# A change to a kernel

A Trainium2 kernel in raw Bass for eight cores. Each change is traced through the code before it is run; then its result is given, and at the end why.

## The inputs

From the reference program:

~~~python
kernel_name = 'mk_cond_resid_d2_seqx_r8_f7ff6c'
~~~

The reference program's inputs, by name, type and shape, before any split over the cores:

~~~text
x: float32 [128, 32, 512]
itok_B_78_3631: int32 [128]
itok_B_2_6: int32 [128]
L0_cond_log_dt: float32 [32]
L0_cond_C: float32 [32, 64, 2]
L0_cond_log_A_real: float32 [32, 64]
L0_cond_A_imag: float32 [32, 64]
L0_cond_D: float32 [32]
L1_cond_W_gate: float32 [1376, 512]
L1_cond_W_up: float32 [1376, 512]
L1_cond_W_down: float32 [512, 1376]
L1_cond_A_gate: float32 [1, 16, 16, 512]
L1_cond_B_gate: float32 [1, 16, 1376, 16]
L1_cond_A_up: float32 [1, 16, 16, 512]
L1_cond_B_up: float32 [1, 16, 1376, 16]
L1_cond_A_down: float32 [1, 16, 16, 1376]
L1_cond_B_down: float32 [1, 16, 512, 16]
~~~

## The kernel

This version passes the check below. Parts that the changes do not touch are left out, as marked.

~~~python
from contextlib import ExitStack
import concourse.bass as bass
from concourse import mybir
F32 = mybir.dt.float32
F16 = mybir.dt.float16
I32 = mybir.dt.int32
ALU = mybir.AluOpType
ACT = mybir.ActivationFunctionType
P = 128
CORES = 8
NB_ALL, NH, NL = 128, 32, 512
NB = NB_ALL // CORES
TOK = NB * NH
NST = 64
FF = 1376
R = 16
NAD = 16
KL = NL // P
FT = (FF + P - 1) // P
G4 = 4
NGRP = NB // G4
GT = G4 * NH
NPAIR = NB // 2
PT = 2 * NH
CA, CC = 16, 32
NE = CA + CC
CHUNK = 64
KZ = 2 * CHUNK + NL
# ... lines 29 to 34 stand in the diff
Y_SCALE = S_K * S_X
O_SCALE = S_ACT * S_W
assert S_T * S_W == 0.5 * G_SCALE and S_T2 * S_W == 0.5 * O_SCALE
# ... lines 38 to 42 left out
TURN = 6.283185
# ... lines 44 to 53 left out
NRAW, NGU = 3, 4
# ... lines 55 to 60 left out
C_LPOS = C_LAG + NE
C_TMASK = C_LPOS + XCOL
C_HPI = C_TMASK + GT
C_BIAS2 = C_HPI + 1
C_SIGN = C_BIAS2 + 1
C_QUARTER = C_SIGN + 1
# ... lines 67 to 73 stand in the diff
BANKS = ((0, 1), (2, 3), (6, 7), (5, 4))
# ... lines 75 to 80 stand in the diff
        def sb(name, shape, dt):
            return ctx.enter_context(nc.sbuf_tensor(name, shape, dt))
        def sem(name):
            return ctx.enter_context(nc.semaphore(name))
        kd = nc.dram_tensor("kd", [NHG * 2, KZ * HG], F16, kind="Internal").ap()
        small_sb = sb("small_sb", [P, N_SMALL], F32)
        ints_sb = sb("ints_sb", [P, N_INT], I32)
        idx = sb("idx", [P, NIDX], I32)
# ... lines 89 to 117 stand in the diff
        sg = early[:, o1:o1 + 4 * TOK].bitcast(F32).rearrange("p (s n) -> p s n", s=2)
# ... lines 119 to 129 stand in the diff
        kt0 = [0]
        A_RAW = 2 * 2 * NL
        def table(n):
            kt0[0] += HG * n
            assert kt0[0] <= NPAIR * FF - A_RAW
# ... lines 135 to 138 left out
        a_rows = kt[:, NPAIR * FF - A_RAW:].rearrange("p (i n) -> p i n", i=2)
# ... lines 140 to 150 left out
        lpos = small_sb[:, C_LPOS:C_TMASK]
# ... lines 152 to 157 left out
        eye = small_sb[:, C_ID:C_ID + P]
# ... lines 159 to 167 left out
        def term(x4, o, i):
            return x4[:, (2 * o + i) * NH:(2 * o + i + 1) * NH]
        ps = ctx.enter_context(nc.psum_tensor("ps", [P, 8, 512], F32))
        K_BANK = (0, 1, 2, 3)
        Y_BANK = (6, 4, 6, 4)
# ... lines 173 to 182 stand in the diff
        s_gb = [sem(f"b_in{i}") for i in range(2)]
        s_idx, s_zero, s_issued = sem("idx_ready"), sem("zeros_ready"), sem("gather_issued")
        s_v, s_a = sem("vector_step"), sem("trig_ready")
        s_mag, s_exp = sem("decay_exponents_ready"), sem("decays_ready")
        s_theta, s_fac2 = sem("angles_ready"), sem("second_factors_ready")
        s_k, s_kh, s_kl = [sem(n) for n in ("kernels_summed", "kernel_high", "kernel_low")]
        s_kz = sem("kernel_zeros_stored")
        s_kw = [sem(f"kernel_stored{i}") for i in range(NHG)]
        s_strip = [sem(f"strips_in{i}") for i in range(NHG)]
        s_xrh, s_xrs, s_xrc = [sem(n) for n in ("xr_high", "xr_scaled", "xr_copied")]
        s_xrl, s_xrd = sem("xr_low"), sem("last_xr_low")
        s_y, s_ym, s_x1, s_xh, s_xl = [sem(n) for n in ("conv_done", "conv_masked", "x1_ready", "x1_high", "x1_low")]
        s_yl, s_ys = sem("conv_low_copied"), sem("conv_parts_summed")
        s_wh, s_wl = sem("w_high"), sem("w_low")
        s_at, s_ah, s_al = [sem(n) for n in ("a_turned", "a_high", "a_low")]
# ... lines 198 to 204 stand in the diff
        s_gu, s_sg, s_af = [sem(n) for n in ("gate_up_done", "silu_done", "gated_done")]
        s_acth, s_actl = sem("act_high"), sem("act_low")
        s_t2, s_t2f, s_t2h, s_t2l = [sem(n) for n in ("t2_summed", "t2_masked", "t2_high", "t2_low")]
        s_d, s_o, s_out = [sem(n) for n in ("down_done", "out_ready", "out_stored")]
        N_SMALL_DMA = 2
        B_PACKS = (3 * 4, 2 * 4)
        def fsize(m):
            return min(P, FF - m * P)
# ... lines 213 to 215 left out
        def split_views(i):
            p = ORDER[i]
            c, n = PIECES[p]
            if p < FT:
                return wgu[:, p % NGU, 0, 0:n], wgu[:, p % NGU, 1, 0:n]
            return wd[:, 0, c - WD0:c - WD0 + n], wd[:, 1, c - WD0:c - WD0 + n]
# ... lines 222 to 228 stand in the diff
        def a_part(e, i, half):
            return a_hl[:, e, 2 * half:2 * half + 2, 2 * i:2 * i + 2].rearrange("p k q g b r -> p k (q g b r)")
# ... lines 231 to 239 stand in the diff
        def strip_load(eng, g, e):
            src = bass.AP(kd.tensor, (g * 2 + e) * KZ * HG, [[HG, CHUNK], [1, STRIP * HG]])
            eng.dma_start(strips[g][e * CHUNK:(e + 1) * CHUNK].rearrange("p n h -> p (n h)"),
                          src).then_inc(s_strip[g], 16)
        block = ctx.enter_context(nc.Block())
        V = {}
        @block.vector
        def _(dve):
            v = nc.vector
            at = V
            def op(name, ins):
                at[name] = len(at) + 1
                ins.then_inc(s_v, 1)
            def after(name):
                dve.wait_ge(s_v, at[name])
            def bc(x, m):
                return x.unsqueeze(2).to_broadcast([x.shape[0], x.shape[1], m])
            stt, ts, tt = v.scalar_tensor_tensor, v.tensor_scalar, v.tensor_tensor
            between = [
                ("a_im", lambda: ts(term(a4, 0, 1), a_im, 1.0, None, ALU.mult)),
                ("minus_a_im", lambda: ts(term(a4, 1, 0), a_im, -1.0, None, ALU.mult)),
                ("c01", lambda: ts(term(c4, 0, 1), c_b, -2.0, None, ALU.mult)),
                ("c10", lambda: ts(term(c4, 1, 0), c_b, -2.0, None, ALU.mult)),
                ("a_im2", lambda: tt(u3, a_im, a_im, ALU.mult)),
# ... lines 264 to 274 stand in the diff
                    if name == "c00":
                        dve.wait_ge(s_small, 16 * N_SMALL_DMA)
                    if name in needs:
                        after(needs[name])
                    op(name, emit())
            dve.wait_ge(s_par, 16)
# ... lines 281 to 417 left out
            def xr_copy(q):
# ... lines 419 to 422 left out
                heads = slice(q * HG, (q + 1) * HG)
                v.tensor_copy(xr_hl[CHUNK:P, :, heads].rearrange("p e h n -> p e (h n)"),
                              xr_hl[0:CHUNK, :, heads].rearrange("p e h n -> p e (h n)")).then_inc(s_xrc, 1)
            def xr_low(q):
                dve.wait_ge(s_xrh, q + 1)
                heads = slice(q * HG, (q + 1) * HG)
                v.scalar_tensor_tensor(xr_l[0:CHUNK, heads].rearrange("p h n -> p (h n)"),
                                       xr_raw[:, q * XR // NHG:(q + 1) * XR // NHG], S_X,
                                       xr_h[0:CHUNK, heads].rearrange("p h n -> p (h n)"),
                                       ALU.mult, ALU.subtract).then_inc(s_xrd, 1)
# ... lines 433 to 444 left out
            def w_low(i):
                hi, lo = split_views(i)
                dve.wait_ge(s_wh, i + 1)
                v.scalar_tensor_tensor(lo, raw_view(i), S_W, hi, ALU.mult, ALU.subtract).then_inc(s_wl, 1)
            def b_low(i, half):
                cols = slice(half * FF, (half + 1) * FF)
                dve.wait_ge(s_bh, i + 1)
                v.scalar_tensor_tensor(b_dense[:, i, 1, cols], b_raw[i][:, cols], S_W, b_dense[:, i, 0, cols],
                                       ALU.mult, ALU.subtract).then_inc(s_bl, 1)
# ... lines 454 to 459 left out
            def a_low(i):
                for half in range(2):
                    dve.wait_ge(s_ah, 2 * i + half + 1)
                    v.scalar_tensor_tensor(a_part(1, i, half), turned_a(i, half), S_W, a_part(0, i, half), ALU.mult,
# ... lines 464 to 491 stand in the diff
            x1_low(0)
            w_low(1)
            conv_add(1)
# ... lines 495 to 513 left out
            masked(T_BANK, S_T / G_SCALE, s_ta, s_tf)
            pair_b_low(2)
            dve.wait_ge(s_th, 1)
# ... lines 517 to 530 stand in the diff
            done = EARLY
            for m in range(FT):
                rows = slice(0, fsize(m))
# ... lines 534 to 537 left out
                v.scalar_tensor_tensor(af[rows, m % 2], ps[rows, BANKS[m % len(BANKS)][1], :], S_ACT / G_SCALE,
                                       sg[rows, m % 2], ALU.mult, ALU.mult).then_inc(s_af, 1)
                dve.wait_ge(s_acth, m + 1)
                v.tensor_tensor(act[rows, m, 1], af[rows, m % 2], act[rows, m, 0], ALU.subtract).then_inc(s_actl, 1)
# ... lines 542 to 560 stand in the diff
        @block.scalar
        def _(act_e):
            s = nc.scalar
            def xr_high(q):
                raw = xr_raw[:, q * XR // NHG:(q + 1) * XR // NHG]
                act_e.wait_ge(s_xr[q], 16)
                s.activation(xr_h[0:CHUNK, q * HG:(q + 1) * HG].rearrange("p h n -> p (h n)"), raw, ACT.Copy,
                             scale=S_X).then_inc(s_xrh, 1)
            def xr_scaled(q):
                raw = xr_raw[:, q * XR // NHG:(q + 1) * XR // NHG]
                act_e.wait_ge(s_xrh, q + 1)
                s.activation(raw, raw, ACT.Copy, scale=S_X).then_inc(s_xrs, 1)
            def w_high(i):
                hi, _ = split_views(i)
                p = ORDER[i]
                act_e.wait_ge(s_w[i % NRAW], 16 * (i // NRAW + 1))
                if NGU <= p < FT:
                    act_e.wait_ge(s_wu, p - NGU + 1)
                if p == FT:
                    act_e.wait_ge(s_bl, 4)
                s.activation(hi, raw_view(i), ACT.Copy, scale=S_W).then_inc(s_wh, 1)
            def sines(i):
                act_e.wait_ge(s_v, V[f"turn{i}"])
                s.activation(sin_t[i][:, :, FAC1], theta[i][:, :, FAC1], ACT.Sin, scale=-TURN).then_inc(s_a, 1)
                s.activation(sin_t[i][:, :, FAC2], theta[i][:, :, FAC2], ACT.Sin, bias=bias2,
                             scale=-TURN).then_inc(s_a, 1)
                act_e.wait_ge(s_v, V[f"size{i}"])
                s.activation(cos_t[i], turns[i][:, :, FAC1], ACT.Sin, bias=half_pi, scale=-TURN).then_inc(s_a, 1)
            def decays(i):
                act_e.wait_ge(s_mag, i + 1)
                s.activation(mag[i], mag[i], ACT.Exp).then_inc(s_exp, 1)
            def kernel_high(i):
                act_e.wait_ge(s_k, i + 1)
# ... lines 594 to 600 stand in the diff
            act_e.wait_ge(s_v, V["turn_step"])
            s.activation(sin1, th1, ACT.Sin, scale=-TURN).then_inc(s_a, 1)
            s.activation(cos1, ab1, ACT.Sin, bias=half_pi, scale=-TURN).then_inc(s_a, 1)
# ... lines 604 to 610 stand in the diff
            xr_high(2)
            sines(2)
            kernel_high(1)
            sines(3)
            act_e.wait_ge(s_kl, 2)
# ... lines 616 to 620 left out
            act_e.wait_ge(s_kl, 3)
# ... lines 622 to 624 left out
            act_e.wait_ge(s_kl, 4)
            kernel_store(s, 3)
            def b_high(i):
                act_e.wait_ge(s_gb[i], 16)
                s.activation(b_dense[:, i, 0], b_raw[i], ACT.Copy, scale=S_W).then_inc(s_bh, 1)
            def a_high(i):
                act_e.wait_ge(s_at, i + 1)
                for half in range(2):
                    s.activation(a_part(0, i, half), turned_a(i, half), ACT.Copy, scale=S_W).then_inc(s_ah, 1)
            def conv_low(g):
# ... lines 635 to 647 stand in the diff
            act_e.wait_ge(s_xrl, NHG - 1)
            conv_low(1)
            act_e.wait_ge(s_xrd, 1)
# ... lines 651 to 660 left out
            act_e.wait_ge(s_tf, 1)
            s.activation(th[:], tf[:], ACT.Copy).then_inc(s_th, 1)
# ... lines 663 to 670 stand in the diff
                act_e.wait_ge(s_gu, m + 1)
                if m >= 2:
                    act_e.wait_ge(s_af, m - 1)
                s.activation(sg[rows, m % 2], ps[rows, BANKS[m % len(BANKS)][0], :], ACT.Silu,
                             scale=1 / G_SCALE).then_inc(s_sg, 1)
                act_e.wait_ge(s_af, m + 1)
                s.activation(act[rows, m, 0], af[rows, m % 2], ACT.Copy).then_inc(s_acth, 1)
# ... lines 678 to 692 stand in the diff
                    s.activation(bd_hl[:, 0], bd_raw, ACT.Copy, scale=S_W).then_inc(s_bdh, 1)
            act_e.wait_ge(s_t2f, 1)
            s.activation(th[:], tf[:], ACT.Copy).then_inc(s_t2h, 1)
        @block.tensor
        def _(pe):
            mm = nc.tensor.matmul
            def kernel_sum(i):
                pe.wait_ge(s_v, V[f"factors{i}"])
                pe.wait_ge(s_fac2, i + 1)
                for h in range(HG):
                    mm(ps[0:CA, K_BANK[i], h:HG * CC:HG], g1[i][:, h, :], fac2[i][:, h, :],
                       start=(h == 0), stop=False, skip_group_check=True)
                mm(ps[0:CA, K_BANK[i], 0:HG], onehot, d_row[:, i * HG:(i + 1) * HG],
# ... lines 706 to 712 stand in the diff
                pe.wait_ge(s_xrc, g + 1)
                if g == 1:
# ... lines 715 to 718 left out
                for hh in heads:
                    h = g * HG + hh
                    for o in range(-1, 2 * KL - 1):
# ... lines 722 to 734 stand in the diff
                f = fsize(m)
                pe.wait_ge(s_wl, split_count(m))
                if m >= len(BANKS):
                    pe.wait_ge(s_af, m - len(BANKS) + 1)
# ... lines 739 to 749 stand in the diff
            def early_gate_up(m, hg):
                heads = slice(hg * HG, (hg + 1) * HG)
# ... lines 752 to 762 stand in the diff
                    last.then_inc(s_wu, 1)
            def pairs_ready(blk):
                pe.wait_ge(s_pk[blk], 16 * B_PACKS[blk])
                if blk:
                    pe.wait_ge(s_pkl, 4)
            def lora_up(m, pairs=range(NPAIR)):
# ... lines 769 to 776 stand in the diff
                pe.wait_ge(s_ga[i], 16)
                if i == 0:
                    pe.wait_ge(s_small, 16 * N_SMALL_DMA)
                else:
                    pe.wait_ge(s_kl, 2)
                for c in range(2 * KL):
                    k, g = c // 2, c % 2
                    bank = ps[:, A_BANK[i] + k // 2, :].rearrange("p (k q g n) -> p k q g n", k=2, q=2, g=2)
                    last = mm(bank[:, k % 2, :, g],
                              a_rows[:, i, g * NL + k * P:g * NL + (k + 1) * P], eye,
                              start=(c % 4 == 0), stop=(c % 4 == 3), skip_group_check=True)
                last.then_inc(s_at, 1)
# ... lines 789 to 801 left out
            for m, hg in ((0, 2), (1, 2), (2, 0), (2, 1), (2, 2), (0, 3), (1, 3)):
                early_gate_up(m, hg)
            pe.wait_ge(s_xl, NHG)
# ... lines 805 to 813 stand in the diff
            gate_up(NEARLY, range(1))
            pe.wait_ge(s_tm, 12)
            pairs_ready(0)
            for m in range(NEARLY):
                lora_up(m, range(NPAIR // 2))
            gate_up(NEARLY, range(1, 2), PASSES[:-1])
            pairs_ready(1)
            lora_up(0, range(NPAIR // 2, NPAIR))
            gate_up(NEARLY, range(1, 2), PASSES[-1:])
# ... lines 823 to 829 stand in the diff
                kf = fsize(m)
# ... lines 831 to 855 stand in the diff
                lora_down_in(m)
            for k in range(2):
                pe.wait_ge(s_af, DOWN_AFTER[k] + 1)
                for m in range(AHEAD):
                    if k == 0:
                        pe.wait_ge(s_wl, split_count(FT + m * NL // WP))
                    down(k, m)
            for m in range(AHEAD, FT):
                pe.wait_ge(s_actl, m + 1)
                lora_down_in(m)
                pe.wait_ge(s_wl, split_count(FT + m * NL // WP))
# ... lines 867 to 879 left out
        def _(sp):
            sp.dma_start(small_sb[:, C_PAR:C_D], small[:, C_PAR:C_D]).then_inc(s_par, 16)
            sp.dma_start(small_sb[:, C_D:], small[:, C_D:]).then_inc(s_small, 16)
            sp.dma_start(ints_sb[:], ints).then_inc(s_small, 16)
# ... lines 884 to 908 left out
            sp.wait_ge(s_kw[NHG - 1], 16)
# ... lines 910 to 914 left out
            def pair_b(blk, jq, copies):
                if late_pair(blk, jq):
                    sp.wait_ge(s_at, 2)
                rows = slice(32 * jq, 32 * jq + 32)
                for r0, e in copies:
                    sp.dma_start(bp[r0:r0 + 32, blk * 4 + jq].rearrange("p g f -> p (g f)"),
                                 b_dense[rows, blk, e, :]).then_inc(s_pk[blk], 16)
            high, low = ((0, 0), (32, 0)), ((64, 1),)
            sp.wait_ge(s_k, NHG)
# ... lines 924 to 934 left out
                w_load(i)
            for k in range(KL - 1):
# ... lines 937 to 943 stand in the diff
            sp.wait_ge(s_out, 16 * (KL + 1))
        @block.gpsimd
        def _(pool):
            g = nc.gpsimd
            g.memset(zrow[:], 0.0).then_inc(s_zero, 1)
# ... lines 949 to 959 stand in the diff
                g.indirect_dma_start(out=dst, out_offset=None, in_=tab,
                                     in_offset=bass.IndirectOffsetOnAxis(ap=idx[:, j:j + 1], axis=0),
                                     engine_sem=s_issued).then_inc(s, 16)
# ... lines 963 to 969 stand in the diff
                                lags.unsqueeze(1).to_broadcast([P, HG, NE]), ALU.mult).then_inc(s_mag, 1)
            def angles(i):
                g.tensor_tensor(theta[i], t_im[:, i * HG:(i + 1) * HG].unsqueeze(2).to_broadcast([P, HG, NE]),
                                lags.unsqueeze(1).to_broadcast([P, HG, NE]), ALU.mult).then_inc(s_theta, 1)
            pool.wait_ge(s_v, V["t_im"])
            angles(0)
            for i in range(NHG):
# ... lines 977 to 983 stand in the diff
                pool.wait_ge(s_a, 2 + 3 * i + 2)
                g.tensor_tensor(fac2[i], mag[i][:, :, FAC2], sin_t[i][:, :, FAC2], ALU.mult).then_inc(s_fac2, 1)
            def xr_low(q):
                raw = xr_raw[:, q * XR // NHG:(q + 1) * XR // NHG]
                gathers_issued()
                pool.wait_ge(s_xrs, q + 1)
                g.tensor_tensor(xr_l[0:CHUNK, q * HG:(q + 1) * HG].rearrange("p h n -> p (h n)"), raw,
                                xr_h[0:CHUNK, q * HG:(q + 1) * HG].rearrange("p h n -> p (h n)"),
                                ALU.subtract).then_inc(s_xrl, 1)
# ... lines 993 to 999 left out
            second_factor(3)
            xr_low(2)
# ... lines 1002 to 1018 stand in the diff
           L1_cond_B_up, L1_cond_A_down, L1_cond_B_down):
    import numpy as np
    import concourse.bacc as bacc
    from concourse.bass_utils import run_bass_kernel_spmd
    def arr(a):
        return np.asarray(a)
# ... lines 1025 to 1029 left out
    wdn = np.zeros((FT * P, NL), np.float32)
    wdn[:FF] = arr(L1_cond_W_down).T
    wall[:, WD0:] = wdn.reshape(FT, P, NL).transpose(1, 0, 2).reshape(P, FT * NL)
# ... lines 1033 to 1041 stand in the diff
    par = [np.broadcast_to(arr(L0_cond_log_dt), (NST, NH)), arr(L0_cond_log_A_real).T, arr(L0_cond_A_imag).T]
    for i, rows in enumerate((slice(0, NST), slice(NST, P))):
        small[rows, C_PAR:C_D] = np.concatenate(par + [c[:, :, i].T, c[:, :, 1 - i].T], axis=1)
    small[:, C_D:C_LAG] = arr(L0_cond_D)
# ... lines 1046 to 1052 stand in the diff
    small[:NST, C_QUARTER] = 0.25
# ... lines 1054 to 1074 stand in the diff
    nc = bacc.Bacc("TRN2", target_bir_lowering=False, num_devices=CORES)
    aps = {k: nc.dram_tensor(k, v.shape, mybir.dt.from_np(v.dtype), kind="ExternalInput").ap()
           for k, v in in_maps[0].items()}
# ... lines 1078 to 1081 stand in the diff
~~~

## The check

Each version is built for the chip and then run in the instruction-level simulator with its race detector on. The run must end, and the outputs must be finite and agree with the reference within bounds. A version can fail by a data race, a semaphore race, a deadlock, NaN or inf, wrong values, a read of memory that it has not written, or a refusal by the build. The simulator fills memory that was never written with NaN and refuses most reads of bytes that still belong to an earlier tile.

## Change 1, to the kernel above

~~~diff
--- before.py
+++ after.py
@@ -29,6 +29,7 @@
 STRIP = KZ - CHUNK
 HG = 8
 NHG = NH // HG
+HQ = HG // 2
 XCOL = KL * NB
 S_K, S_X, S_W, S_T, S_ACT, S_T2 = 256.0, 8.0, 256.0, 4.0, 4.0, 2.0
 G_SCALE = S_X * S_W
@@ -67,7 +68,7 @@
 C_ONE = C_QUARTER + 1
 C_ID = C_ONE + CA
 N_SMALL = C_ID + P
-NIDX = NB + 2 + NGRP
+NIDX = 2 + NGRP
 N_INT = NB + 2 * NIDX
 PASSES = ((0, 0), (1, 0), (0, 1))
 NEARLY = 3
@@ -75,6 +76,8 @@
 WARM = 28
 AHEAD = 8
 DOWN_BANK = (4, 0, 1, 2, 3)
+AD_BEFORE = (5, 6, 7)
+AD_PARTS = ((0, 1), (2, 3), (4, 5), (6, 7), (8, 9), (10,))
 def build(nc, small, ints, xr, xa, wall, a_tab, b_tab, ad_tab, bd_tab, out):
     ctx = ExitStack()
     with ctx:
@@ -89,29 +92,29 @@
         wgu = sb("wgu", [P, NGU, 2, WP], F16)
         wd = sb("wd", [P, 2, FT * NL], F16)
         wraw = sb("wraw", [P, NRAW, WP], F32)
-        x1 = sb("x1", [P, NH, KL, NB], F32)
-        xs = sb("xs", [P, 2, KL, NB, NH], F16)
+        x1 = sb("x1", [P, NHG, 2, KL, HQ, NB], F32)
+        xs = sb("xs", [P, 2, NHG, 2, KL, HQ, NB], F16)
         a_hl = sb("a_hl", [P, 2, KL, NGRP, 2, G4, R], F16)
-        ad_hl = sb("ad_hl", [P, NGRP, FT, 2, G4, R], F16)
+        ad_hl = sb("ad_hl", [P, FT, NGRP, 2, G4, R], F16)
         bp = sb("bp", [P, NPAIR, 2, FF], F16)
         early = sb("early", [P, 2 * NH * 2 * 4 * NB + HG * 2 * STRIP], F16)
         stage = sb("stage", [P, 2 * 2 * 2 * FF], F16)
-        mask = sb("mask", [P, XCOL], F32)
-        y_low = sb("y_low", [P, HG, XCOL], F32)
+        mask = sb("mask", [P, 2, KL, HQ, NB], F32)
         lenf = sb("lenf", [P, NB], F32)
         tf = sb("tf", [P, NGRP, GT], F32)
         th = sb("th", [P, NGRP, GT], F16)
         tl = sb("tl", [P, NGRP, GT], F16)
         tm = sb("tm", [P, 2, NPAIR, PT], F16)
-        zrow = sb("zrow", [P, 2, P], F16)
+        zrow = sb("zrow", [P, P], F16)
         khl = sb("khl", [CA, NHG, 2, CC, HG], F16)
         warm = sb("warm", [NH, 2], F32)
         chain = sb("chain", [P, 62 * NH], F32)
+        y_low = tm[:].rearrange("p g j n -> p (g j n)").bitcast(F32).rearrange("p (n b) -> p n b", b=NB)
         XR = NH * 4 * NB * 2
         xr_hl = early[:, 0:2 * XR].rearrange("p (e h n) -> p e h n", e=2, h=NH)
         xr_h, xr_l = xr_hl[:, 0], xr_hl[:, 1]
         strips2 = early[:, 2 * XR:2 * XR + 2 * HG * STRIP].rearrange("p (s n h) -> p s n h", s=2, h=HG)
-        strips_late = ad_hl[:].rearrange("p q m e b r -> p (q m e b r)")[:, 0:HG * STRIP]
+        strips_late = ad_hl[:].rearrange("p m q e b r -> p (m q e b r)")[:, 0:HG * STRIP]
         strips = [strips2[:, 0], strips2[:, 1], strips_late.rearrange("p (n h) -> p n h", h=HG), strips2[:, 0]]
         act = early[:, 0:2 * FT * TOK].rearrange("p (m e n) -> p m e n", m=FT, e=2)
         o1 = 2 * FT * TOK
@@ -119,11 +122,13 @@
         kd_zeros = tf[0:2 * NHG].rearrange("p q n -> p (q n)").bitcast(F16)[:, 0:(P - 1) * HG]
         xr_raw = stage[0:CHUNK, 0:2 * XR].bitcast(F32)
         b_dense = stage[:, :].rearrange("p (s e f) -> p s e f", s=2, e=2)
-        ad_raw = stage[:, 0:2 * NB * FT * R].bitcast(F32).rearrange("p (b n) -> p b n", b=NB)
-        bd_raw = stage[:, 0:2 * NGRP * NL].bitcast(F32).rearrange("p (q n) -> p q n", q=NGRP)
+        ad_rows = stage[:, 0:4 * FF].bitcast(F32).rearrange("p (i n) -> p i n", i=2)
+        bd_raw = stage[:, 4 * FF:4 * FF + 2 * NGRP * NL].bitcast(F32).rearrange("p (q n) -> p q n", q=NGRP)
         b_raw = [wd[:, e, 0:4 * FF].bitcast(F32) for e in range(2)]
         bd_hl = a_hl[:].rearrange("p e k q g b r -> p (e k q g b r)").rearrange("p (e q n) -> p e q n", e=2, q=NGRP)
-        out_sb = xs[:].rearrange("p e k b h -> p (e k b h)").bitcast(F32)
+        out_sb = xs[:].rearrange("p e g j k h b -> p (e g j k h b)").bitcast(F32)
+        x1_k = x1[:].rearrange("p g j k h b -> p (g j) k (h b)")
+        xs_k = [xs[:, e].rearrange("p g j k h b -> p (g j) k (h b)") for e in range(2)]
         af = early[:, o1 + 4 * TOK:o1 + 8 * TOK].bitcast(F32).rearrange("p (s n) -> p s n", s=2) \
             if o1 + 8 * TOK <= 2 * XR + 2 * HG * STRIP else sb("af", [P, 2, TOK], F32)
         kt = bp[:].rearrange("p j g f -> p (j g f)").bitcast(F32)
@@ -173,10 +178,10 @@
         A_BANK = (4, 0)
         DOWN_AFTER = [max(m for m in range(FT) if DOWN_BANK[k] in BANKS[m % len(BANKS)]) for k in range(2)]
         T_BANK, T2_BANK = 4, 5
-        HALVES = (range(NGRP // 2), range(NGRP // 2, NGRP))
+        HALVES = (slice(0, NHG // 2), slice(NHG // 2, NHG))
         T2_AFTER = max(m for m in range(FT) if T2_BANK in BANKS[m % len(BANKS)])
-        s_par, s_small, s_gad, s_gbd = [sem(n) for n in ("parameters_in", "small_in", "ad_in", "bd_in")]
-        s_ga = [sem(f"a_in{i}") for i in range(2)]
+        s_par, s_small, s_gbd = [sem(n) for n in ("parameters_in", "small_in", "bd_in")]
+        s_ga, s_gad = [[sem(f"{n}_in{i}") for i in range(2)] for n in ("a", "ad")]
         s_xa = [sem(f"x_in{g}") for g in range(NHG)]
         s_xr = [sem(f"xr_in{i}") for i in range(NHG)]
         s_w = [sem(f"w_in{i}") for i in range(NRAW)]
@@ -198,7 +203,7 @@
         s_bh, s_bl = sem("b_high"), sem("b_low")
         s_pkl = sem("b_low_paired")
         s_pk = [sem(f"b_paired{i}") for i in range(2)]
-        s_adh, s_ads, s_adl = [sem(n) for n in ("ad_high", "ad_scaled", "ad_low")]
+        s_adt, s_adh, s_adl = [sem(n) for n in ("ad_turned", "ad_high", "ad_low")]
         s_bdh, s_bdl = sem("bd_high"), sem("bd_low")
         s_ta, s_tf, s_th, s_tl, s_tm = [sem(n) for n in ("t_summed", "t_masked", "t_high", "t_low", "t_paired")]
         s_wu = sem("gate_up_weights_used")
@@ -222,7 +227,7 @@
         def split_count(piece):
             return ORDER.index(piece) + 1
         def conv_sums(g, e):
-            banks = ps[:, Y_BANK[g]:Y_BANK[g] + 2, :].rearrange("p k (h e n) -> p (k h) e n", e=2, n=XCOL)
+            banks = ps[:, Y_BANK[g]:Y_BANK[g] + 2, :].rearrange("p j (n e b) -> p (j n) e b", e=2, b=NB)
             return banks[:, :, e]
         def turned_a(i, half):
             return ps[:, A_BANK[i] + half, :].rearrange("p (k n) -> p k n", k=2)
@@ -231,9 +236,28 @@
         def late_pair(blk, jq):
             return (blk * 4 + jq + 1) * 2 * FF > 2 * (NPAIR * FF - A_RAW)
         def group_x1(g):
-            return x1[:, g * HG:(g + 1) * HG].rearrange("p h k b -> p (h k b)")
-        def group_xs(g, e, k):
-            return xs[:, e, k, :, g * HG:(g + 1) * HG].rearrange("p b h -> p h b")
+            return x1[:, g].rearrange("p j k h b -> p (j k h b)")
+        def group_xs(g, e):
+            return xs[:, e, g].rearrange("p j k h b -> p (j k h b)")
+        def tokens(x):
+            return x.rearrange("p (h b) -> p h b", b=NB)
+        def adapters(x, q):
+            return tokens(x)[:, :, q * G4:(q + 1) * G4]
+        def by_quads(x):
+            return x.rearrange("p (g n) -> p g n", n=HQ * NB)
+        def pair_t(t, ph):
+            return t.rearrange("p (q f) (h b) -> p q f h b", f=2, b=2)[:, :, ph]
+        def pair_cols(t, ph):
+            return t.rearrange("p q (h b) -> p q h b", b=G4)[:, :, :, 2 * ph:2 * ph + 2]
+        def ad_round(i):
+            return range(4 * i, min(4 * i + 4, FT))
+        def ad_bank(m):
+            return BANKS[(AD_BEFORE[m // 4] + 2) % len(BANKS)][m % 4 // 2]
+        def turned_ad(ms):
+            n = len(ms) * P * 2
+            return ps[0:fsize(ms[0]), ad_bank(ms[0]), 0:n].rearrange("p (q n) -> p q n", n=G4 * R)
+        def ad_part(e, ms):
+            return ad_hl[0:fsize(ms[0]), ms[0]:ms[-1] + 1, :, e].rearrange("p m q b r -> p (m q) (b r)")
         def kernel_store(eng, i):
             dst = bass.AP(kd.tensor, (i * 2 * KZ + P - 1) * HG, [[CC * HG, CA], [KZ * HG, 2], [1, CC * HG]])
             eng.dma_start(dst, khl[:, i].rearrange("a e c h -> a e (c h)")).then_inc(s_kw[i], 16)
@@ -264,11 +288,8 @@
                 ("c00", lambda: ts(term(c4, 0, 0), c_a, sign2, None, ALU.mult)),
                 ("lenf", lambda: v.tensor_copy(lenf[:], ints_sb[:, 0:NB])),
                 ("c11", lambda: ts(term(c4, 1, 1), term(c4, 0, 0), -1.0, None, ALU.mult)),
-                ("mask", lambda: tt(mask[:].rearrange("p (k b) -> p k b", k=KL),
-                                    lenf[:].unsqueeze(1).to_broadcast([P, KL, NB]),
-                                    lpos.rearrange("p (k b) -> p k b", k=KL), ALU.is_gt)),
             ]
-            needs = {"c11": "c00", "mask": "lenf"}
+            needs = {"c11": "c00"}
             def fill():
                 if between:
                     name, emit = between.pop(0)
@@ -464,28 +485,31 @@
                                            ALU.subtract).then_inc(s_al, 1)
             def conv_add(g):
                 ym = tf[:].rearrange("p q n -> p (q n)")
-                ym_h = ym.rearrange("p (h n) -> p h n", h=HG)
-                mask_h = mask[:].unsqueeze(1).to_broadcast([P, HG, XCOL])
+                flat_mask = mask[:].rearrange("p j k h b -> p (j k h b)")
                 dve.wait_ge(s_y, g + 1)
                 if g:
                     dve.wait_ge(s_x1, g)
                 dve.wait_ge(s_yl, g + 1)
-                v.scalar_tensor_tensor(ym_h, conv_sums(g, 0), 1 / Y_SCALE, y_low[:], ALU.mult, ALU.add).then_inc(s_ys, 1)
+                v.scalar_tensor_tensor(ym.rearrange("p (n b) -> p n b", b=NB), conv_sums(g, 0), 1 / Y_SCALE, y_low,
+                                       ALU.mult, ALU.add).then_inc(s_ys, 1)
                 dve.wait_ge(s_ys, g + 1)
-                v.tensor_tensor(ym_h, ym_h, mask_h, ALU.mult).then_inc(s_ym, 1)
+                v.tensor_tensor(ym, ym, flat_mask, ALU.mult).then_inc(s_ym, 1)
                 dve.wait_ge(s_ym, g + 1)
                 dve.wait_ge(s_xa[g], 16)
                 v.tensor_tensor(group_x1(g), group_x1(g), ym, ALU.add).then_inc(s_x1, 1)
             def x1_low(g):
                 dve.wait_ge(s_xh, g + 1)
-                for k in range(KL):
-                    last = v.scalar_tensor_tensor(group_xs(g, 1, k), x1[:, g * HG:(g + 1) * HG, k, :], S_X,
-                                                  group_xs(g, 0, k), ALU.mult, ALU.subtract)
-                last.then_inc(s_xl, 1)
+                v.scalar_tensor_tensor(group_xs(g, 1), group_x1(g), S_X, group_xs(g, 0), ALU.mult,
+                                       ALU.subtract).then_inc(s_xl, 1)
             w_low(0)
             kernel_low(3)
             xr_low(3)
             a_low(0)
+            for j in range(2):
+                op(f"mask{j}", tt(mask[:, j], lenf[:].unsqueeze(1).unsqueeze(1).to_broadcast([P, KL, HQ, NB]),
+                                  lpos.rearrange("p (k b) -> p k b", k=KL).unsqueeze(2).to_broadcast([P, KL, HQ, NB]),
+                                  ALU.is_gt))
+            after("mask1")
             conv_add(0)
             xr_copy(2)
             a_low(1)
@@ -517,14 +541,17 @@
             def t_rows(r0, t):
                 for i in range(4):
                     g, ph = i // 2, i % 2
-                    v.tensor_copy(tm[r0:r0 + 32, g].rearrange("p (q h) c -> p q h c", h=2)[:, :, ph, :],
-                                  t[32 * i:32 * i + 32, :, PT * ph:PT * ph + PT]).then_inc(s_tm, 1)
+                    v.tensor_copy(pair_t(tm[r0:r0 + 32, g], ph), pair_cols(t[32 * i:32 * i + 32], ph)).then_inc(s_tm, 1)
             v.tensor_tensor(tl[:], tf[:], th[:], ALU.subtract).then_inc(s_tl, 1)
             t_rows(64, th)
             dve.wait_ge(s_tl, 1)
             t_rows(32, tl)
             pair_b_low(3)
             w_low(EARLY - 1)
+            def ad_low(i):
+                dve.wait_ge(s_adh, i + 1)
+                v.scalar_tensor_tensor(ad_part(1, AD_PARTS[i]), turned_ad(AD_PARTS[i]), S_W, ad_part(0, AD_PARTS[i]),
+                                       ALU.mult, ALU.subtract).then_inc(s_adl, 1)
             def bd_low():
                 dve.wait_ge(s_bdh, 1)
                 v.scalar_tensor_tensor(bd_hl[:, 1], bd_raw, S_W, bd_hl[:, 0], ALU.mult, ALU.subtract).then_inc(s_bdl, 1)
@@ -542,19 +569,22 @@
                 for _ in SPLIT_AT[m]:
                     w_low(done)
                     done += 1
+                if m in AD_BEFORE:
+                    for i in range(2):
+                        ad_low(2 * AD_BEFORE.index(m) + i)
                 if m == 8:
                     bd_low()
             masked(T2_BANK, S_T2 / O_SCALE, s_t2, s_t2f)
             dve.wait_ge(s_t2h, 1)
             v.tensor_tensor(tl[:], tf[:], th[:], ALU.subtract).then_inc(s_t2l, 1)
             def result(k, groups, bank):
-                b = slice(groups[0] * G4, (groups[-1] + 1) * G4)
-                v.scalar_tensor_tensor(out_sb[:, k * TOK:(k + 1) * TOK].rearrange("p (b h) -> p b h", b=NB)[:, b],
-                                       ps[:, bank, :].rearrange("p (b h) -> p b h", b=NB)[:, b], 1 / O_SCALE,
-                                       x1[:, :, k, b].rearrange("p h b -> p b h"), ALU.mult, ALU.add).then_inc(s_o, 1)
+                cols = slice(groups.start * HG * NB, groups.stop * HG * NB)
+                v.scalar_tensor_tensor(by_quads(out_sb[:, k * TOK:(k + 1) * TOK][:, cols]), by_quads(ps[:, bank, cols]),
+                                       1 / O_SCALE, x1_k[:, 2 * groups.start:2 * groups.stop, k], ALU.mult,
+                                       ALU.add).then_inc(s_o, 1)
             for k in range(KL - 1):
                 dve.wait_ge(s_d, k + 1)
-                result(k, range(NGRP), DOWN_BANK[k])
+                result(k, slice(0, NHG), DOWN_BANK[k])
             for i, groups in enumerate(HALVES):
                 dve.wait_ge(s_d, KL + i)
                 result(KL - 1, groups, DOWN_BANK[KL - 1 + i])
@@ -594,7 +624,7 @@
                 s.activation(khl[:, i, 0].rearrange("a c h -> a (c h)"), ps[0:CA, K_BANK[i], 0:HG * CC], ACT.Copy,
                              scale=S_K).then_inc(s_kh, 1)
             act_e.wait_ge(s_zero, 1)
-            s.activation(warm[:, 0:1], zrow[0:NH, 0, 0:1], ACT.Sin)
+            s.activation(warm[:, 0:1], zrow[0:NH, 0:1], ACT.Sin)
             xr_high(0)
             xr_scaled(0)
             xr_high(1)
@@ -604,7 +634,7 @@
             sines(0)
             for i in range(NHG):
                 decays(i)
-            s.activation(warm[:, 1:2], zrow[0:NH, 0, 0:1], ACT.Sin)
+            s.activation(warm[:, 1:2], zrow[0:NH, 0:1], ACT.Sin)
             kernel_high(0)
             xr_scaled(1)
             sines(1)
@@ -635,13 +665,10 @@
                 act_e.wait_ge(s_y, g + 1)
                 if g:
                     act_e.wait_ge(s_ys, g)
-                s.activation(y_low[:], conv_sums(g, 1), ACT.Copy, scale=1 / Y_SCALE).then_inc(s_yl, 1)
+                s.activation(y_low, conv_sums(g, 1), ACT.Copy, scale=1 / Y_SCALE).then_inc(s_yl, 1)
             def x1_high(g):
                 act_e.wait_ge(s_x1, g + 1)
-                for k in range(KL):
-                    last = s.activation(group_xs(g, 0, k), x1[:, g * HG:(g + 1) * HG, k, :], ACT.Copy, scale=S_X)
-                last.then_inc(s_xh, 1)
-            conv_low(0)
+                s.activation(group_xs(g, 0), group_x1(g), ACT.Copy, scale=S_X).then_inc(s_xh, 1)
             for i in range(2):
                 a_high(i)
             x1_high(0)
@@ -663,8 +690,8 @@
             act_e.wait_ge(s_th, 1)
             for i in range(4):
                 g, ph = i // 2, i % 2
-                s.activation(tm[0:32, g].rearrange("p (q h) c -> p q h c", h=2)[:, :, ph, :],
-                             th[32 * i:32 * i + 32, :, PT * ph:PT * ph + PT], ACT.Copy).then_inc(s_tm, 1)
+                s.activation(pair_t(tm[0:32, g], ph), pair_cols(th[32 * i:32 * i + 32], ph),
+                             ACT.Copy).then_inc(s_tm, 1)
             done = EARLY
             for m in range(FT):
                 rows = slice(0, fsize(m))
@@ -678,15 +705,11 @@
                 for _ in SPLIT_AT[m]:
                     w_high(done)
                     done += 1
-                if m == 4:
-                    act_e.wait_ge(s_gad, 16 * NB)
-                    for q in range(NGRP):
-                        raw = ad_raw[:, q * G4:(q + 1) * G4]
-                        s.activation(ad_hl[:, q, :, 0].rearrange("p m b r -> p b m r"),
-                                     raw.rearrange("p b (m r) -> p b m r", r=R), ACT.Copy,
-                                     scale=S_W).then_inc(s_adh, 1)
-                        act_e.wait_ge(s_adh, q + 1)
-                        s.activation(raw, raw, ACT.Copy, scale=S_W).then_inc(s_ads, 1)
+                if m in AD_BEFORE:
+                    i = AD_BEFORE.index(m)
+                    act_e.wait_ge(s_adt, i + 1)
+                    for part in AD_PARTS[2 * i:2 * i + 2]:
+                        s.activation(ad_part(0, part), turned_ad(part), ACT.Copy, scale=S_W).then_inc(s_adh, 1)
                 if m == 8:
                     act_e.wait_ge(s_gbd, 16 * NGRP)
                     act_e.wait_ge(s_ta, 1)
@@ -706,7 +729,7 @@
                    start=False, stop=True, skip_group_check=True).then_inc(s_k, 1)
             def warm_up(n):
                 for _ in range(n):
-                    mm(ps[:, T2_BANK, 0:P], zrow[:, 0, :], zrow[:, 0, :], start=True, stop=True)
+                    mm(ps[:, T2_BANK, 0:P], zrow[:], zrow[:], start=True, stop=True)
             kernel_sum(0)
             warm_up(WARM)
             def conv(g, heads=range(HG)):
@@ -722,13 +745,12 @@
                         k0 = (o + 1) // 2
                         par = o % 2
                         ncol = NB * (KL - k0)
-                        cols = slice(NB * k0, NB * k0 + ncol)
                         t = strips[g][:, CHUNK * (o + 1):CHUNK * (o + 1) + P, hh]
                         xc = slice(par * XCOL, par * XCOL + ncol)
                         first, final = o == -1, o == 2 * KL - 2
-                        bank = Y_BANK[g] + hh // (HG // 2)
-                        y = ps[:, bank, :].rearrange("p (h e n) -> p h e n", e=2, n=XCOL)[:, hh % (HG // 2), :, cols]
-                        last = mm(y, t, xr_hl[:, :, h, xc], start=first, stop=final, skip_group_check=True)
+                        y = ps[:, Y_BANK[g] + hh // HQ, :].rearrange("p (k h e b) -> p k h e b", k=KL, h=HQ, e=2)
+                        last = mm(y[:, k0:, hh % HQ], t, xr_hl[:, :, h, xc].rearrange("p e (k b) -> p k e b", b=NB),
+                                  start=first, stop=final, skip_group_check=True)
                 if hh == HG - 1:
                     last.then_inc(s_y, 1)
             def gate_up(m, halves=range(2), passes=PASSES):
@@ -739,11 +761,11 @@
                 for g in halves:
                     if BANKS[m % len(BANKS)][g] == T_BANK:
                         pe.wait_ge(s_tf, 1)
-                    o = ps[0:f, BANKS[m % len(BANKS)][g], :]
+                    o = by_quads(ps[0:f, BANKS[m % len(BANKS)][g], :])
                     for we, xe in passes:
                         for k in range(KL):
                             c = (g * KL + k) * f
-                            last = mm(o, wgu[:, m % NGU, we, c:c + f], xs[:, xe, k].rearrange("p b h -> p (b h)"),
+                            last = mm(o, wgu[:, m % NGU, we, c:c + f], xs_k[xe][:, :, k],
                                       start=(k == 0 and we == 0 and xe == 0), stop=False)
                 if 1 in halves and PASSES[-1] in passes:
                     last.then_inc(s_wu, 1)
@@ -752,11 +774,11 @@
                 pe.wait_ge(s_wl, split_count(m))
                 pe.wait_ge(s_xl, hg + 1)
                 for g in range(2):
-                    o = ps[:, BANKS[m][g], :].rearrange("p (b h) -> p b h", b=NB)[:, :, heads]
+                    o = by_quads(ps[:, BANKS[m][g], heads.start * NB:heads.stop * NB])
                     for we, xe in PASSES:
                         for k in range(KL):
                             c = (g * KL + k) * P
-                            last = mm(o, wgu[:, m, we, c:c + P], xs[:, xe, k, :, heads],
+                            last = mm(o, wgu[:, m, we, c:c + P], xs_k[xe][:, 2 * hg:2 * hg + 2, k],
                                       start=(hg == 0 and k == 0 and we == 0 and xe == 0), stop=False,
                                       skip_group_check=True)
                 if hg == NHG - 1:
@@ -769,8 +791,9 @@
                 f = fsize(m)
                 for g in range(2):
                     for j in pairs:
-                        last = mm(ps[0:f, BANKS[m % len(BANKS)][g], j * PT:(j + 1) * PT], bp[0:96, j, g, m * P:m * P + f],
-                                  tm[0:96, g, j, :], start=False, stop=(j == NPAIR - 1), skip_group_check=(m < NEARLY))
+                        o = tokens(ps[0:f, BANKS[m % len(BANKS)][g], :])[:, :, 2 * j:2 * j + 2]
+                        last = mm(o, bp[0:96, j, g, m * P:m * P + f],
+                                  tm[0:96, g, j].rearrange("p (h b) -> p h b", b=2), start=False, stop=(j == NPAIR - 1), skip_group_check=(m < NEARLY))
                 if NPAIR - 1 in pairs:
                     last.then_inc(s_gu, 1)
             def turn_a(i):
@@ -805,9 +828,9 @@
             for q in range(NGRP):
                 for k in range(KL):
                     for ae, xe in PASSES:
-                        last = mm(ps[:, T_BANK, q * GT:(q + 1) * GT],
+                        last = mm(ps[:, T_BANK, q * GT:(q + 1) * GT].rearrange("p (g h b) -> p g h b", h=HQ, b=G4),
                                   a_hl[:, ae, k, q].rearrange("p g b r -> p (g b r)"),
-                                  xs[:, xe, k, q * G4:(q + 1) * G4, :].rearrange("p b h -> p (b h)"),
+                                  xs_k[xe][:, :, k].rearrange("p g (h b) -> p g h b", b=NB)[:, :, :, q * G4:(q + 1) * G4],
                                   start=(k == 0 and ae == 0 and xe == 0), stop=(k == KL - 1 and xe == 1))
             last.then_inc(s_ta, 1)
             early_gate_up(2, 3)
@@ -823,7 +846,23 @@
             for m in range(1, NEARLY):
                 lora_up(m, range(NPAIR // 2, NPAIR))
             lora_up(NEARLY)
+            def turn_ad(i):
+                pe.wait_ge(s_af, AD_BEFORE[i] - 1)
+                if i == 0:
+                    for j in range(2):
+                        pe.wait_ge(s_gad[j], 16)
+                for m in ad_round(i):
+                    for j in range(2):
+                        at = (m % 2 * 2 + j) * P
+                        last = mm(ps[0:fsize(m), ad_bank(m), at:at + P], ad_rows[:, j, m * P:m * P + fsize(m)], eye,
+                                  start=(m % 2 == 0 and j == 0), stop=(j == 1 and (m % 2 == 1 or m == FT - 1)),
+                                  skip_group_check=True)
+                last.then_inc(s_adt, 1)
             for m in range(NEARLY + 1, FT):
+                if m in AD_BEFORE:
+                    turn_ad(AD_BEFORE.index(m))
+                if m - 2 in AD_BEFORE:
+                    pe.wait_ge(s_adl, 2 * AD_BEFORE.index(m - 2) + 2)
                 gate_up(m)
                 lora_up(m)
             def lora_down_in(m):
@@ -831,25 +870,28 @@
                 for q in range(NGRP):
                     cols = slice(q * GT, (q + 1) * GT)
                     for e in range(2):
-                        last = mm(ps[:, T2_BANK, cols], ad_hl[0:kf, q, m].rearrange("p e b r -> p (e b r)"),
-                                  act[0:kf, m, e, cols], start=(m == 0 and q == 0 and e == 0),
+                        last = mm(ps[:, T2_BANK, cols].rearrange("p (h b) -> p h b", b=G4), ad_hl[0:kf, m, q].rearrange("p e b r -> p (e b r)"),
+                                  adapters(act[0:kf, m, e], q), start=(m == 0 and q == 0 and e == 0),
                                   stop=(m == FT - 1 and q == NGRP - 1 and e == 1), skip_group_check=True)
                 if m == FT - 1:
                     last.then_inc(s_t2, 1)
-            def down(k, m, groups=range(NGRP), bank=None):
+            def down(k, m, groups=slice(0, NHG), bank=None):
                 kf = fsize(m)
                 w = slice(m * NL + k * P, m * NL + (k + 1) * P)
-                cols = slice(groups[0] * GT, (groups[-1] + 1) * GT)
+                cols = slice(groups.start * HG * NB, groups.stop * HG * NB)
                 for we, ae in PASSES:
                     mm(ps[:, bank or DOWN_BANK[k], cols], wd[0:kf, we, w], act[0:kf, m, ae, cols],
                        start=(m == 0 and we == 0 and ae == 0), stop=False)
-            def lora_down_out(k, groups=range(NGRP), bank=None):
-                for q in groups:
+            def lora_down_out(k, groups=slice(0, NHG), bank=None):
+                heads = slice(groups.start * HG, groups.stop * HG)
+                for q in range(NGRP):
+                    o = adapters(ps[:, bank or DOWN_BANK[k], :], q)[:, heads]
                     for be, t in ((0, th), (0, tl), (1, th)):
-                        last = mm(ps[:, bank or DOWN_BANK[k], q * GT:(q + 1) * GT], bd_hl[:, be, q, k * P:(k + 1) * P],
-                                  t[:, q, :], start=False, stop=(be == 1 and q == groups[-1]))
+                        last = mm(o, bd_hl[:, be, q, k * P:(k + 1) * P],
+                                  t[:, q].rearrange("p (h b) -> p h b", b=G4)[:, heads], start=False,
+                                  stop=(be == 1 and q == NGRP - 1))
                 last.then_inc(s_d, 1)
-            pe.wait_ge(s_adl, NGRP)
+            pe.wait_ge(s_adl, len(AD_PARTS))
             pe.wait_ge(s_af, T2_AFTER + 1)
             for m in range(AHEAD):
                 pe.wait_ge(s_actl, m + 1)
@@ -937,7 +979,7 @@
                 sp.wait_ge(s_o, k + 1)
                 sp.dma_start(out[k], out_sb[:, k * TOK:(k + 1) * TOK]).then_inc(s_out, 16)
             for i, groups in enumerate(HALVES):
-                cols = slice(groups[0] * GT, (groups[-1] + 1) * GT)
+                cols = slice(groups.start * HG * NB, groups.stop * HG * NB)
                 sp.wait_ge(s_o, KL + i)
                 sp.dma_start(out[KL - 1, :, cols],
                              out_sb[:, (KL - 1) * TOK:KL * TOK][:, cols]).then_inc(s_out, 16)
@@ -949,11 +991,10 @@
             g.memset(kd_zeros, 0.0).then_inc(s_zero, 1)
             pool.wait_ge(s_small, 16 * N_SMALL_DMA)
             adp, base = ints_sb[:, NB:NB + NIDX], ints_sb[:, NB + NIDX:]
-            g.tensor_scalar(idx[:, 0:NB], adp[:, 0:NB], float(P), None, ALU.mult).then_inc(s_idx, 1)
-            g.tensor_scalar(idx[:, NB:], adp[:, NB:], float(R), None, ALU.mult).then_inc(s_idx, 1)
+            g.tensor_scalar(idx[:], adp, float(R), None, ALU.mult).then_inc(s_idx, 1)
+            pool.wait_ge(s_idx, 1)
+            g.tensor_tensor(idx[:], idx[:], base, ALU.add).then_inc(s_idx, 1)
             pool.wait_ge(s_idx, 2)
-            g.tensor_tensor(idx[:], idx[:], base, ALU.add).then_inc(s_idx, 1)
-            pool.wait_ge(s_idx, 3)
             gathers = [0]
             def gather(dst, tab, j, s):
                 gathers[0] += 1
@@ -963,7 +1004,7 @@
             def gathers_issued():
                 pool.wait_ge(s_issued, gathers[0])
             for i in range(2):
-                gather(b_raw[i], b_tab, NB + i, s_gb[i])
+                gather(b_raw[i], b_tab, i, s_gb[i])
             gathers_issued()
             def exponents(i):
                 g.tensor_tensor(mag[i], d_re[:, i * HG:(i + 1) * HG].unsqueeze(2).to_broadcast([P, HG, NE]),
@@ -977,7 +1018,7 @@
                 exponents(i)
             angles(1)
             for i in range(2):
-                gather(a_rows[:, i], a_tab, NB + i, s_ga[i])
+                gather(a_rows[:, i], a_tab, i, s_ga[i])
             def second_factor(i):
                 gathers_issued()
                 pool.wait_ge(s_exp, i + 1)
@@ -1002,17 +1043,10 @@
             for i in range(2):
                 pool.wait_ge(s_pk[i], 16 * B_PACKS[i])
             pool.wait_ge(s_pkl, 4)
-            for b in range(NB):
-                gather(ad_raw[:, b], ad_tab, b, s_gad)
-            gathers_issued()
+            for i in range(2):
+                gather(ad_rows[:, i], ad_tab, i, s_gad[i])
             for q in range(NGRP):
-                pool.wait_ge(s_ads, q + 1)
-                g.tensor_tensor(ad_hl[:, q, :, 1].rearrange("p m b r -> p b m r"),
-                                ad_raw[:, q * G4:(q + 1) * G4].rearrange("p b (m r) -> p b m r", r=R),
-                                ad_hl[:, q, :, 0].rearrange("p m b r -> p b m r"), ALU.subtract).then_inc(s_adl, 1)
-            pool.wait_ge(s_adl, NGRP)
-            for q in range(NGRP):
-                gather(bd_raw[:, q], bd_tab, NB + 2 + q, s_gbd)
+                gather(bd_raw[:, q], bd_tab, 2 + q, s_gbd)
             gathers_issued()
 def kernel(x, itok_B_78_3631, itok_B_2_6, L0_cond_log_dt, L0_cond_C, L0_cond_log_A_real, L0_cond_A_imag, L0_cond_D,
            L1_cond_W_gate, L1_cond_W_up, L1_cond_W_down, L1_cond_A_gate, L1_cond_B_gate, L1_cond_A_up,
@@ -1033,9 +1067,7 @@
     a_tab = np.concatenate([arr(a)[0].reshape(NAD * R, NL) for a in (L1_cond_A_gate, L1_cond_A_up)], axis=1)
     b_tab = np.concatenate([arr(b)[0].transpose(0, 2, 1).reshape(NAD * R, FF) for b in (L1_cond_B_gate, L1_cond_B_up)],
                            axis=1)
-    ad_tab = np.zeros((NAD, R, FT * P), np.float32)
-    ad_tab[:, :, :FF] = arr(L1_cond_A_down)[0]
-    ad_tab = ad_tab.reshape(NAD, R, FT, P).transpose(0, 3, 2, 1).reshape(NAD * P, FT * R)
+    ad_tab = arr(L1_cond_A_down)[0].reshape(NAD * R, FF)
     bd_tab = arr(L1_cond_B_down)[0].transpose(0, 2, 1).reshape(NAD * R, NL)
     c = arr(L0_cond_C)
     small = np.zeros((P, N_SMALL), np.float32)
@@ -1046,7 +1078,7 @@
     rows = np.arange(P)
     small[:, C_LAG:C_LPOS] = np.concatenate([CC * np.arange(CA), np.arange(CC)])
     small[:, C_LPOS:C_TMASK] = (rows[:, None] + P * np.arange(KL)).repeat(NB, axis=1)
-    small[:, C_TMASK:C_HPI] = (rows % CHUNK // R)[:, None] == np.arange(GT) // NH
+    small[:, C_TMASK:C_HPI] = (rows % CHUNK // R)[:, None] == np.arange(GT) % G4
     small[:, C_HPI] = TWO_PI / 4
     small[:NST, C_BIAS2] = TWO_PI / 4
     small[:, C_SIGN] = np.where(rows < NST, 2.0, -2.0)
@@ -1054,21 +1086,18 @@
     small[:, C_ONE] = 1.0
     small[:, C_ID:] = np.eye(P)
     length, adapter = arr(itok_B_78_3631), arr(itok_B_2_6)
-    base = np.zeros((P, NIDX), np.int32)
-    base[:, 0:NB] = rows[:, None]
-    base[:, NB:] = (rows % R)[:, None]
+    base = (rows % R)[:, None].repeat(NIDX, axis=1)
     in_maps, arrays = [], {}
     for core in range(CORES):
         mine = slice(core * NB, (core + 1) * NB)
         xb, ad = arr(x)[mine], adapter[mine]
         ints = np.zeros((P, N_INT), np.int32)
         ints[:, 0:NB] = length[mine]
-        ints[:, NB:2 * NB] = ad
-        ints[:, 2 * NB:2 * NB + 2] = ad.reshape(2, 8).T[rows // R]
-        ints[:, 2 * NB + 2:NB + NIDX] = ad.reshape(NGRP, G4).T[rows % CHUNK // R]
+        ints[:, NB:NB + 2] = ad.reshape(2, 8).T[rows // R]
+        ints[:, NB + 2:NB + NIDX] = ad.reshape(NGRP, G4).T[rows % CHUNK // R]
         ints[:, NB + NIDX:] = base
         xr = xb.reshape(NB, NH, KL, 2, CHUNK)[..., ::-1].transpose(4, 1, 3, 2, 0).reshape(CHUNK, -1)
-        xa = xb.reshape(NB, NH, KL, P).transpose(3, 1, 2, 0).reshape(P, -1)
+        xa = xb.reshape(NB, NHG, 2, HQ, KL, P).transpose(5, 1, 2, 4, 3, 0).reshape(P, -1)
         arrays = {"small": small, "ints": ints, "xr": xr, "xa": xa, "wall": wall, "a_tab": a_tab,
                   "b_tab": b_tab, "ad_tab": ad_tab, "bd_tab": bd_tab}
         in_maps.append({k: np.ascontiguousarray(v) for k, v in arrays.items()})
@@ -1078,4 +1107,4 @@
     y = nc.dram_tensor("y", (KL, P, TOK), F32, kind="ExternalOutput").ap()
     build(nc, out=y, **aps)
     r = run_bass_kernel_spmd(nc, in_maps, core_ids=list(range(CORES)))
-    return np.concatenate([r.results[i]["y"].reshape(NL, NB, NH).transpose(1, 2, 0) for i in range(CORES)], axis=0)
+    return np.concatenate([r.results[i]["y"].reshape(NL, NH, NB).transpose(2, 1, 0) for i in range(CORES)], axis=0)
~~~

### Trace

1. The diff in order.
 - Constants: `HQ` = 4, `NIDX` from 22 to 6, and new `AD_BEFORE` and `AD_PARTS`.
 - Buffers: `x1` and `xs` become group/quad-major, `ad_hl` becomes m-major and `mask` grows to full width. `y_low` becomes a float32 view of `tm`, and `zrow` shrinks.
 - Views: `ad_rows` and `bd_raw` lie in `stage`; `x1_k` and `xs_k` are new.
 - Semaphores: `s_gad` becomes a pair, `s_adt` is new, `s_ads` is gone.
 - Helpers: `conv_sums`, `group_x1`, `group_xs`, `turned_ad`, `ad_part` and others.
 - Vector: the mask moves before `conv_add(0)`; `conv_add`, `x1_low`, `t_rows`, `ad_low` and `result` change.
 - Scalar: `conv_low` and `x1_high` are rewritten, the call `conv_low(0)` is deleted, and the adapter split reads PSUM.
 - Tensor: outputs take token order (h, b); `turn_ad` is added.
 - GpSimd: one index scaling, two `ad` gathers. Host: tables and layouts.

2. Space. `mask` goes from 64 to 512 float32, +1792 bytes. `y_low` as its own tensor was 8 * 64 * 4 = 2048 bytes and is gone. `zrow` loses 256 bytes and `idx` 64. `x1`, `xs` and `ad_hl` keep their element counts. The total falls.

3. Indices. `idx[:]` is scaled by R (`s_idx` 1), waited for, added to `base` (`s_idx` 2), waited for. The columns are 0 and 1 for a, b and ad, and 2 to 5 for bd; that is 6 = `NIDX`. The host fills `NB:NB+2`, `NB+2:NB+NIDX` and `NB+NIDX:`, with `base` of shape [128, 6] and `N_INT` = 16 + 12. These agree.

4. Convolution shapes. The bank view is (k h e b) = 4 * 4 * 2 * 16 = 512. For o = -1, k0 = 0: the output is [P, 4, 2, 16], and the input `xr_hl[:, :, h, 64:128]` rearranges to [P, 4, 2, 16]. For o = 2, k0 = 1 and ncol = 48, giving [P, 3, 2, 16] on both sides. For o = 6, k0 = 3 gives [P, 1, 2, 16]. `conv_sums` merges j (step 512) with n (16 of step 32), so it is [P, 32, 16]. `y_low` is 2 * 8 * 64 float16 = 512 float32, also [P, 32, 16]. The order (j k h b) matches `group_x1` and the mask.

5. Does `y_low` in `tm` collide with `t_rows`? The `tm` writes follow `s_tf` and `s_th`. They come from the T sums, which read `xs` after `pe.wait_ge(s_xl, NHG)`; that follows every `conv_add`. The last read of `y_low` is therefore over before `tm` is filled.

6. Gate, T and LoRA operands. `xs_k[xe][:, :, k]` is [P, 8, 64] against `by_quads` [f, 8, 64]. The T matmul takes [P, 8, 4, 4] on both sides, 128 columns. `lora_up` writes [f, 32, 2] from a [96, 32, 2] view. Each stays inside one bank. `pair_t(...)` and `pair_cols(...)` are both [32, 4, 32, 2].

7. Adapter turn. For m = 0, 1 the columns start at 0, 128, 256 and 384, so `turned_ad` is [128, 8, 64]; `ad_part` merges m (step 512) with q (step 128) to [128, 8, 64]. For m = 10, `fsize` is 96 and the view is [96, 4, 64]. `ad_rows` ends at 5504 float16 elements of `stage`, and `bd_raw` runs from 5504 to 9600, below 11008. Round 0 uses BANKS[(5 + 2) % 4] = (5, 4), last used by m = 3. `turn_ad(0)` waits `s_af` >= 4, so m = 3 has been read. `gate_up(7)` comes after the wait for `s_adl` >= 2, so its bank is free. The turn itself holds.

8. The mask. `mask0` and `mask1` are emitted just ahead of `conv_add(0)`, followed by `after("mask1")`. The vector increments of `s_v` are counted by `op`, so this wait is for both. `lenf` comes from the `between` list, whose remaining handling is partly in lines left out; nothing printed contradicts it.

9. The deleted call. On the scalar engine the sequence after the definitions is now:
 `for i in range(2): a_high(i)`
 `x1_high(0)`
 `act_e.wait_ge(s_xrl, NHG - 1)`
 `conv_low(1)`.
 Before the change `conv_low(0)` stood in front of `a_high`. Is its increment supplied elsewhere? `conv_low(g)` ends with `.then_inc(s_yl, 1)`, the only printed increment of `s_yl`. No added line of the diff calls `conv_low(0)`, and none outside `conv_low` increments `s_yl`. `conv_low` is a local of the scalar block, defined just above this sequence, so lines left out before it cannot call it; those left out after it stand behind `conv_low(1)`.

10. Does `conv_add(0)` still need the value? It keeps `dve.wait_ge(s_yl, g + 1)`, that is `s_yl` >= 1, and then reads `y_low`. Its increments follow in order: `s_ys`, `s_ym`, and only then `s_x1`.

11. Following both queues:
 - Scalar: `a_high(0)` and `a_high(1)` wait for `s_at` 1 and 2 from `turn_a`. Then `x1_high(0)` does `act_e.wait_ge(s_x1, 1)`.
 - Vector: `a_low(0)` needs `s_ah` 1 and 2, which `a_high(0)` gives. The mask completes. `conv_add(0)` passes `s_y` >= 1 once the PE has summed group 0, and stops at `s_yl` >= 1 with `s_yl` = 0.
 - `s_x1` stays 0, because its only printed increment ends `conv_add`.
 - Scalar stays at `x1_high(0)`, so `conv_low(1)`, the next source of `s_yl`, is never reached.
 Vector waits for scalar and scalar for vector, on every schedule. Could hidden vector lines 281 to 417 increment `s_yl`? The passing code had one `conv_low` per group, matching the thresholds 1 to 4 exactly; an additional increment would have let a wait pass early.

12. Is anything met before this point? The index path (step 3), the zero row, now `zrow[0:NH, 0:1]` and `zrow[:]` of a [128, 128] tensor, and the convolution writes (step 4) are all consistent. The adapter gathers and `turn_ad` lie after the stop. The build-time shapes in steps 4 to 7 match, and GpSimd's operands remain in SBUF, in line with the Trainium skill's PSUM page, which gives GpSimd no PSUM access.

13. Weighing. The one fault found is certain: `s_yl` never reaches 1 while `conv_add(0)` and `x1_high(0)` wait on each other. No build refusal or earlier race follows from the printed lines. The forecast is a run that never ends.

Verdict before the run: it deadlocks (chance of passing: 3 in 100).

### Result

The version deadlocked.

~~~text
DeadlockException: Deadlock detected!
simulate(): machine quiescent with 8 timeline(s) still parked — deadlock:
  Core 0: DVE waits for ACT, ACT waits for DVE.
  Core 0: DVE is stuck at I-247 (TensorScalarPtr, kernel.py:493): conv_low_copied (Sem151) is 0 and must be >= 1. ACT I-528 (Activation, kernel.py:668) would add 1, but comes 2 instructions after I-524, where ACT is stuck; 2 more instructions would add to it.
  Core 0: ACT is stuck at I-524 (Activation, kernel.py:671): x1_ready (Sem148) is 0 and must be >= 1. DVE I-252 (TensorTensor, kernel.py:499) would add 1, but comes 3 instructions after I-247, where DVE is stuck; 3 more instructions would add to it.
  Core 0: PL is stuck at I-2300 (EventSemaphore, just before kernel.py:1001): b_paired0 (Sem161) is 0 and must be >= 192. SP I-2182 (DMACopy, kernel.py:962) would add 16, but SP is stuck at it; 11 more instructions would add to it.
  Core 0: SP is stuck at I-2182 (DMACopy, kernel.py:962): b_high (Sem158) is 0 and must be >= 2. ACT I-531 (Activation, kernel.py:659) would add 1, but comes 4 instructions after I-524, where ACT is stuck; 1 more instruction would add to it.
  Core 0: PE is stuck at I-887 (EventSemaphore, just before kernel.py:781): a_low (Sem157) is 2 and must be >= 4. DVE I-256 (TensorScalarPtr, kernel.py:484) would add 1, but comes 5 instructions after I-247, where DVE is stuck; 1 more instruction would add to it.
~~~

## Trying a fix

Steps 9 to 11 found it. `conv_low_copied` (`s_yl`) is 0 where DVE I-247 needs 1, and `x1_ready` (`s_x1`) is 0 where ACT I-524 needs 1. The deleted call `conv_low(0)` must return ahead of `x1_high(0)`, in its old place before `a_high`.

~~~diff
--- before.py
+++ after.py
@@ -670,4 +670,5 @@
                 act_e.wait_ge(s_x1, g + 1)
                 s.activation(group_xs(g, 0), group_x1(g), ACT.Copy, scale=S_X).then_inc(s_xh, 1)
+            conv_low(0)
             for i in range(2):
                 a_high(i)
~~~

Four calls of `conv_low` again match the four waits of `conv_add`, and the scalar order is the one that passed before. The waits of PL, SP and PE hang on the same cycle. The risk lies in what the stop hid: `y_low` inside `tm`, the adapter turn and the new token order. The counts there, such as six increments of `s_adl` and `s_af` before each reused bank, recount correctly, so a pass is likely. Chance of passing: 90 in 100.

The patched version passed the check.

The pass confirms that restoring `conv_low(0)` ends the deadlock, and that nothing behind it fails the check; the patched version was not run on a chip. The patch cures the fault and gives up no part of the change. The cause's "must return" holds for "ahead of `x1_high(0)`", not for "in its old place before `a_high`": both `a_high` calls had completed when ACT stopped, so a place after their loop would also break the cycle.

## Why change 1 failed

The rule comes from the code and the message: a wait cannot be met when its only remaining increments lie behind an instruction that itself depends on that wait. Before the change, the call stood ahead of the first scalar instruction that needs a result of `conv_add`. A chip would hang too: the Trainium skill's page on debugging hangs lists unsatisfiable semaphore waits as a cause, and its PSUM page gives ScalarE and VectorE strict FIFO queues.

The trace in hindsight. The forecast was right. Steps 9 to 11 decided it, and they hold.

Step 11 inferred that no left-out vector line increments `s_yl`. The message settles it: the count is 0, and I-528 plus 2 more instructions are all that would add to it, which are groups 1 to 3. It likewise settles `s_x1`: I-252 plus 3 more, one for each of four groups. Step 8 left the handling of `lenf` partly open. DVE stood at I-247, past the mask, so `after("mask1")` was met, and the patched version passes with the same mask code. The trace named no second fault, and the pass shows none.

To carry over. When a diff rewrites a helper and a call to it disappears next to the edited definition, list the semaphore that the helper increments. Check that each wait on it, from the first group on, still has its producer ahead of any instruction that depends on that wait.
